# A change to a kernel

A Trainium2 kernel in raw Bass. Each change is traced through the code before it is run; then its result is given, and at the end why.

## The inputs

The reference program's inputs, by name, type and shape:

~~~text
L0_attn_x: float32 [1, 2048, 128]
L0_attn_Wq: float32 [128, 128]
L0_attn_bq: float32 [128]
L0_attn_Wk: float32 [128, 128]
L0_attn_bk: float32 [128]
L0_attn_Wv: float32 [128, 128]
L0_attn_bv: float32 [128]
L0_attn_Wo: float32 [128, 128]
L0_attn_bo: float32 [128]
L0_attn_Wpk: float32 [128, 128]
L0_attn_bpk: float32 [128]
L0_attn_Wpq: float32 [128, 128]
L0_attn_bpq: float32 [128]
L0_attn_rel_emb: float32 [128, 128]
L0_ffn_q_nw: float32 [255, 128]
L0_ffn_q_nb: float32 [255]
L0_ffn_q_w1: float32 [256, 128, 16]
L0_ffn_q_b1: float32 [256, 16]
L0_ffn_q_w2: float32 [256, 16, 128]
L0_ffn_q_b2: float32 [256, 128]
L0_ffn_k_nw: float32 [255, 128]
L0_ffn_k_nb: float32 [255]
L0_ffn_k_w1: float32 [256, 128, 16]
L0_ffn_k_b1: float32 [256, 16]
L0_ffn_k_w2: float32 [256, 16, 128]
L0_ffn_k_b2: float32 [256, 128]
L0_ffn_v_nw: float32 [255, 128]
L0_ffn_v_nb: float32 [255]
L0_ffn_v_w1: float32 [256, 128, 16]
L0_ffn_v_b1: float32 [256, 16]
L0_ffn_v_w2: float32 [256, 16, 128]
L0_ffn_v_b2: float32 [256, 128]
L0_ffn_f_nw: float32 [255, 128]
L0_ffn_f_nb: float32 [255]
L0_ffn_f_w1: float32 [256, 128, 16]
L0_ffn_f_b1: float32 [256, 16]
L0_ffn_f_w2: float32 [256, 16, 128]
L0_ffn_f_b2: float32 [256, 128]
L0_c: float32 [1, 128]
L0_wmod: float32 [128, 768]
~~~

## The kernel

This version passes the check below. Parts that the changes do not touch are left out, as marked.

~~~python
from contextlib import ExitStack
import numpy as np
import concourse.bass as bass
from concourse import mybir
ALU = mybir.AluOpType
ACT = mybir.ActivationFunctionType
AX = mybir.AxisListType
F32 = mybir.dt.float32
BF16 = mybir.dt.bfloat16
I32 = mybir.dt.int32
P = 128
D = 128
T = 2048
NT = T // P
BANK = 512
NB = T // BANK
H = 16
DK = D // H
SPAN = 64
R = 2 * SPAN
SCALE = float((3 * DK) ** -0.5)
# ... lines 22 to 24 left out
ROW_QK = len(PART_A) * DK
# ... lines 26 to 40 left out
    _, left, right = near_far(i)
    pieces = [(True, *left), (False, *right)]
    total = sum(b - a for _, a, b in pieces)
    size = total // FU
# ... lines 45 to 54 left out
FU = 4
# ... lines 56 to 58 left out
N_A = N_C2P + N_WIN + N_FAR + 1
RING = 3
# ... lines 61 to 64 left out
def setup_phase(nc, a, keep, scratch):
    x_nat, ident, modc, x_all = keep["x_nat"], keep["ident"], keep["modc"], None
    with ExitStack() as ctx:
        def sb(name, shape, dt=F32):
            return ctx.enter_context(nc.sbuf_tensor(name, shape, dt))
        def sem(name):
            return keep["semaphores"].enter_context(nc.semaphore(name))
# ... lines 72 to 100 left out
        mod_ps, xt_ps, pos_ps, qk_ps, aux_ps, v_ps, wo_ps = (
            sem(n) for n in ("mod_ps", "xt_ps", "pos_ps", "qk_ps", "aux_ps", "v_ps", "wo_ps"))
        xn_ok, hT_ok, pos_ok, q_ok, k_ok, ends_ok, wog_ok, v_ok, mod_ok = (
            sem(n) for n in ("xn_ok", "hT_ok", "pos_ok", "su_q_ok", "su_k_ok", "ends_ok", "wog_ok", "v_ok", "mod_ok"))
        ext_ok, q_parts, k_parts, k_left, aux_ok, aux_parts, stored = (
            sem(n) for n in ("ext_ok", "q_parts", "k_parts", "k_left", "aux_ok", "aux_parts", "stored"))
        var_ok, rstd_ok = sem("var_ok"), sem("rstd_ok")
        block = ctx.enter_context(nc.Block())
# ... lines 109 to 328 left out
def attention_phase(nc, keep, scratch):
    ident = keep["ident"]
    with ExitStack() as ctx:
        def sb(name, shape, dt=F32):
            return ctx.enter_context(nc.sbuf_tensor(name, shape, dt))
        def sem(name):
            return keep["semaphores"].enter_context(nc.semaphore(name))
        ring = ctx.enter_context(nc.psum_tensor("at_ring", [P, RING, BANK], F32))
        scores = ctx.enter_context(nc.psum_tensor("at_scores", [P, 2, 2, BANK], F32))
# ... lines 338 to 350 left out
        prob = sb("at_prob", [P, 4, 2 * BANK])
# ... lines 352 to 357 left out
        made, v_ok = sem("at_made"), sem("vh_ok")
# ... lines 359 to 361 left out
        score, exped, pv, ctx_kept = (sem(n) for n in ("score", "exped", "pv", "ctx_kept"))
        ctx_out = [sem("ctx_out0"), sem("ctx_out1")]
        block = ctx.enter_context(nc.Block())
# ... lines 365 to 380 left out
        def iterations(eng, run):
            run(0, 0, None, 1)
            run(1, 1, 0, 0)
            with eng.Fori(0, H // 2 - 2) as pair:
                run(2 * pair + 2, 0, 2 * pair + 1, 1)
                run(2 * pair + 3, 1, 2 * pair + 2, 0)
            run(H - 2, 0, H - 3, 1)
            run(H - 1, 1, H - 2, 0)
            run(None, 0, H - 1, 1)
# ... lines 390 to 470 left out
            def run(ha, pa, hb, pb):
                if ha is None:
                    return
                if not (isinstance(ha, int) and ha == 0):
                    mask_classes(ha)
                if not isinstance(ha, int) or ha > 1:
                    pool.wait_ge(pv, (ha - 1) * N_B)
                nc.gpsimd.tensor_copy(vh[:, pa, :, 0:DK], keep["v_all"][:, :, bass.ds(ha * DK, DK)]).then_inc(v_ok, 1)
            iterations(pool, run)
        @block.tensor
        def _(pe):
# ... lines 482 to 545 left out
            def scores_b(hb, pb, n):
                j, half = divmod(n, 2)
# ... lines 548 to 555 left out
                for b in range(2):
                    bank = scores[:, half, b, :]
                    i = first = 4 * (2 * half + b)
                    while i < first + 4:
# ... lines 560 to 574 left out
                        else:
# ... lines 576 to 578 left out
                            last = nc.tensor.matmul(bank[:, o:o + P * (e - i)],
                                                    (lb if i > j else rb)[:, pb, P * j:P * (j + 1)],
                                                    qb[:, pb, P * i:P * e], start=True, stop=True,
                                                    skip_group_check=True)
                            i = e
                last.then_inc(score, 1)
            def values_b(hb, pb, n):
                j, half = divmod(n, 2)
# ... lines 587 to 591 left out
                for b in range(2):
                    g = 2 * half + b
                    last = nc.tensor.matmul(ctx_ps[32 * g:32 * (g + 1), :], vh[:, pb, j, :],
                                            prob[:, n % 4, b * BANK:(b + 1) * BANK], start=(j == 0), stop=(j == NT - 1),
                                            skip_group_check=True)
                last.then_inc(pv, 1)
            def run(ha, pa, hb, pb):
                for kind, n in merged(ha, hb):
                    if kind == "a":
                        unit_a(ha, pa, n)
                    else:
                        scores_b(hb, pb, n)
                        if n > 1:
                            values_b(hb, pb, n - 2)
                if hb is not None:
                    values_b(hb, pb, N_B - 2)
                    values_b(hb, pb, N_B - 1)
            iterations(pe, run)
        @block.scalar
        def _(act):
            def run(ha, pa, hb, pb):
                for kind, n in merged(ha, hb):
# ... lines 614 to 621 left out
                    elif n < N_C2P:
                        act.wait_ge(unit, ha * (N_A - 1) + pos + 1)
                        half, qh, g = n // 4, n // 2 % 2, n % 2
# ... lines 625 to 639 left out
        def _(dve):
            nc.vector.memset(mx[:], -3.0e38).then_inc(cleared, 1)
            dve.wait_ge(cleared, 1)
            def run(ha, pa, hb, pb):
                if ha is not None:
# ... lines 645 to 664 left out
                    turned, left = ring[0:NT, (N_A - 1) % RING, 0:P], mleft[:, pa, :]
# ... lines 666 to 682 left out
    (step, _), _ = rows.ap
    return bass.AP(rows.tensor, rows.offset, [[1, CL], [step, DK], [1, TABW]])
def repeated(rows):
    (step, _), _ = rows.ap
# ... lines 687 to 690 left out
def output_phase(nc, keep, scratch):
    with ExitStack() as ctx:
        def sb(name, shape, dt=F32):
            return ctx.enter_context(nc.sbuf_tensor(name, shape, dt))
        def sem(name):
            return keep["semaphores"].enter_context(nc.semaphore(name))
        PART = T // DK
        ps = ctx.enter_context(nc.psum_tensor("ou_ps", [P, 8, BANK], F32))
        ctxT = sb("ou_ctxT", [P, T])
        den = sb("ou_den", [P, PART])
        spread = sb("ou_spread", [P, DK, H, DK])
        ones_row = sb("ou_ones", [1, P])
        loaded, made, inverse, bias_ps, biased, spread_ps, normed, out_ps, added = (
            sem(n) for n in ("ou_loaded", "ou_made", "inverse", "bias_ps", "ou_biased", "spread_ps", "normed",
                             "out_ps", "added"))
        block = ctx.enter_context(nc.Block())
        @block.sync
        def _(sp):
            den_src, ctx_src = scratch["ctx"][:, DK, :], scratch["ctx"][:, 0:DK, :]
            (head, _), (one, _) = den_src.ap
            sp.dma_start(den[:], bass.AP(den_src.tensor, den_src.offset, [[head, H], [PART * one, DK], [one, PART]])
                         ).then_inc(loaded, 16)
            for b in range(NB):
                cols = slice(b * BANK, (b + 1) * BANK)
                sp.dma_start(ctxT[:, cols], ctx_src[:, :, cols]).then_inc(loaded, 16)
        @block.gpsimd
        def _(pool):
            nc.gpsimd.memset(ones_row[:], 1.0).then_inc(made, 1)
            nc.gpsimd.memset(spread[:], 1.0).then_inc(made, 1)
            pool.wait_ge(made, 2)
            for n, sign in enumerate((1, -1)):
                nc.gpsimd.affine_select(out=spread[:], in_=spread[:], compare_op=ALU.is_ge, fill=0.0, base=0,
                                        pattern=[[-sign, DK], [-sign * DK, H], [0, DK]], channel_multiplier=sign
                                        ).then_inc(made, 1)
                pool.wait_ge(made, 3 + n)
        @block.tensor
        def _(pe):
# ... lines 728 to 731 left out
            for c in range(DK):
                b, half = divmod(c, 2)
# ... lines 734 to 746 left out
        def _(dve):
            dve.wait_ge(bias_ps, 1)
            nc.vector.tensor_tensor(keep["x_nat"][:], keep["x_nat"][:], ps[:, 4:5, 0:D].to_broadcast([P, NT, D]), ALU.add
                                    ).then_inc(biased, 1)
# ... lines 751 to 763 left out
NODES = 2 ** DEPTH - 1
LEAVES = 2 ** DEPTH
LW = 16
W1, W2, B1, B2 = 0, LW * D, 2 * LW * D, 2 * LW * D + LW
LEAF_ROW = B2 + D
SCALE_F = float(D ** -0.5)
def norm_phase(nc, a, keep):
    x_nat, ident, modc = keep["x_nat"], keep["ident"], keep["modc"]
    xf, xfT = keep["xf"], keep["xfT"]
    with ExitStack() as ctx:
        def sb(name, shape, dt=F32):
            return ctx.enter_context(nc.sbuf_tensor(name, shape, dt))
        def sem(name):
            return keep["semaphores"].enter_context(nc.semaphore(name))
# ... lines 778 to 784 left out
        rows_ps, vec, var_ok, rstd_ok, pooled, turned = (
            sem(n) for n in ("rows_ps", "no_vec", "no_var_ok", "no_rstd_ok", "pooled", "turned"))
        xf_ok, xfT_ok, nodes_in = sem("xf_ok"), sem("xfT_ok"), sem("nodes_in")
        block = ctx.enter_context(nc.Block())
        @block.sync
        def _(sp):
            nodes, n_loads = keep["nodes"], 0
            for n, tree in enumerate("qkvf"):
                sp.dma_start(nodes["nw"][:, n, :], a[f"{tree}_nwT"]).then_inc(nodes_in, 16)
                for c, size in enumerate(NODE_CHUNK):
                    sp.dma_start(nodes["nb"][0:size, n, c:c + 1], a[f"{tree}_nb"][c * P:c * P + size, :]
                                 ).then_inc(nodes_in, 16)
            for c, size in enumerate(NODE_CHUNK):
                sp.dma_start(nodes["paths"][0:size, c, :], a["paths"][c * P:c * P + size, :]).then_inc(nodes_in, 16)
            sp.dma_start(nodes["turns"][:], a["turns"]).then_inc(nodes_in, 16)
            sp.dma_start(nodes["number"][:], a["number"]).then_inc(nodes_in, 16)
            sp.wait_ge(nodes_in, 16 * (3 * 4 + 4))
        @block.gpsimd
        def _(pool):
# ... lines 804 to 820 left out
        def _(pe):
            for n, col in enumerate((4, 3)):
                last = nc.tensor.matmul(ps[:, 0, n * D:(n + 1) * D], modc[:, col:col + 1].to_broadcast([P, P]),
                                        ident[:], start=True, stop=True)
            last.then_inc(rows_ps, 1)
            for t in range(NT):
                pe.wait_ge(xf_ok, t + 1)
                last = nc.tensor.transpose(ps[:, 4 + t // 4, t % 4 * P:(t % 4 + 1) * P], xf[:, t, :], ident[:])
                if t % 4 == 3:
                    last.then_inc(turned, 1)
        @block.vector
        def _(dve):
# ... lines 833 to 838 left out
            def statistics(x, r):
                for t in range(NT):
                    ins = nc.vector.bn_stats(stats[:, t, :], x[:, t, :])
                step(ins)
                for t in range(NT):
                    ins = nc.vector.bn_aggr(mv[:, r, t, :], stats[:, t, :])
# ... lines 845 to 849 left out
            for t in range(NT):
                ins = nc.vector.tensor_scalar(h2[:, t, :], x_nat[:, t, :], mv[:, 0, t, 0:1], rstd[:, 0, t:t + 1],
# ... lines 852 to 863 left out
SLOTS = 4
NODE_CHUNK = (P, NODES - P)
def leaves_phase(nc, a, trees, keep, out=None):
    tag, N = trees[0], len(trees)
    ident, x, srcT, nodes, leaf = keep["ident"], keep["xf"], keep["xfT"], keep["nodes"], keep["leaf"]
    tree_no = ["qkvf".index(tree) for tree in trees]
    assert NT == SLOTS * NB and BANK == SLOTS * P
    with ExitStack() as ctx:
        def sb(name, shape, dt=F32):
            return ctx.enter_context(nc.sbuf_tensor(f"le_{tag}_{name}", shape, dt))
        def sem(name):
            return keep["semaphores"].enter_context(nc.semaphore(f"le_{tag}_{name}"))
# ... lines 876 to 878 left out
        ROUTE, NAMED = SLOTS, SLOTS + 2
        BACK = SLOTS
        rows = sb("rows", [P, SLOTS, LEAF_ROW])
        index = sb("index", [P, SLOTS], I32)
        prod1 = sb("prod1", [P, LW, D])
        prod2 = sb("prod2", [P, SLOTS, LW, D])
        hid = sb("hid", [P, SLOTS, 3, LW])
        went = sb("went", [P, 2, BANK], BF16)
        hit = sb("hit", [P, 2, BANK], BF16)
        if out is not None:
            mixT = sb("mixT", [P, SLOTS, D])
            outs = sb("outs", [P, SLOTS, D])
        gathered, summed, kept = sems("gathered"), sems("summed"), sems("kept")
        if out is not None:
            finished, stored = sems("finished"), sems("stored")
            back = sem("back")
        indexed, asked, multiplied, reduced, biased, active, scaled, b2_read = (
            sem(n) for n in ("indexed", "asked", "multiplied", "reduced", "biased", "active", "scaled", "b2_read"))
        logits, decided, counted, found, named, routed = (
            sem(n) for n in ("logits", "decided", "counted", "found", "named", "routed"))
        block = ctx.enter_context(nc.Block())
        def lots(eng, run, first=None):
# ... lines 901 to 914 left out
        def _(pool):
            def run(n, k, uses, _lot, _next):
                pool.wait_ge(routed, uses + 1)
                for s in range(SLOTS):
                    pool.wait_ge(scaled, SLOTS * uses + s + 1)
                    pool.wait_ge(b2_read, SLOTS * uses + s + 1)
                    nc.gpsimd.tensor_copy(index[:, s:s + 1], leaf[:, tree_no[n], bass.ds(tile_of(k, s), 1)]
                                          ).then_inc(indexed, 1)
                    pool.wait_ge(indexed, SLOTS * uses + s + 1)
                    pool.sem_inc(asked, 1)
                    nc.gpsimd.indirect_dma_start(rows[:, s, :], None, a[f"{trees[n]}_leaves"],
                                                 bass.IndirectOffsetOnAxis(ap=index[:, s:s + 1], axis=0)
                                                 ).then_inc(gathered[s], 16)
            lots(pool, run)
        @block.vector
        def _(dve):
            def decide(n, lot):
                dve.wait_ge(logits, lot + 1)
                for c, size in enumerate(NODE_CHUNK):
                    nc.vector.tensor_scalar(went[0:size, c, :], ps[0:size, ROUTE + c, :],
                                            nodes["nb"][0:size, tree_no[n], c:c + 1], 0.0, ALU.add, ALU.is_gt
                                            ).then_inc(decided, 1)
            def find(lot):
                dve.wait_ge(counted, lot + 1)
                for c in range(2):
                    nc.vector.tensor_scalar(hit[:, c, :], ps[:, ROUTE + c, :], nodes["turns"][:, c:c + 1], None,
                                            ALU.is_equal).then_inc(found, 1)
            def keep_leaves(n, b, lot):
                dve.wait_ge(named, lot + 1)
                nc.vector.tensor_copy(leaf[:, tree_no[n], bass.ds(SLOTS * b, SLOTS)], ps[:, NAMED, 0:SLOTS]
                                      ).then_inc(routed, 1)
# ... lines 946 to 949 left out
            def hidden(n, k, uses, s):
                row, item = rows[:, s, :], SLOTS * uses + s
                dve.wait_ge(gathered[s], 16 * uses + 16)
                nc.vector.tensor_tensor(prod1[:], row[:, W1:W2].rearrange("p (l d) -> p l d", d=D),
                                        x[:, bass.ds(tile_of(k, s), 1), :].to_broadcast([P, LW, D]), ALU.mult
                                        ).then_inc(multiplied, 1)
                dve.wait_ge(multiplied, item + 1)
                nc.vector.tensor_reduce(hid[:, s, 0, :], prod1[:], AX.X, ALU.add).then_inc(reduced, 1)
                dve.wait_ge(reduced, item + 1)
                nc.vector.tensor_tensor(hid[:, s, 1, :], hid[:, s, 0, :], row[:, B1:B2], ALU.add).then_inc(biased, 1)
                if out is None:
                    dve.wait_ge(biased, item + 1)
                    nc.vector.tensor_scalar(hid[:, s, 2, :], hid[:, s, 1, :], 0.0, None, ALU.max).then_inc(active, 1)
            def run(n, k, uses, lot, nxt):
                hidden(n, k, uses, 0)
                hidden(n, k, uses, 1)
                if nxt is not None:
                    decide(nxt, lot)
                hidden(n, k, uses, 2)
                if nxt is not None:
                    find(lot)
                hidden(n, k, uses, 3)
                if nxt is not None:
                    keep_leaves(nxt, k, lot)
            lots(dve, run, first)
        @block.scalar
        def _(act):
            act.sem_inc(scaled, SLOTS)
            for s in range(SLOTS):
                act.sem_inc(kept[s], 1)
                if out is not None:
                    act.sem_inc(finished[s], 1)
                    act.sem_inc(stored[s], 1)
            def scale(uses, s):
                item = SLOTS * uses + s
                if out is not None:
                    act.wait_ge(biased, item + 1)
                    nc.scalar.activation(hid[:, s, 2, :], hid[:, s, 1, :], ACT.Gelu).then_inc(active, 1)
                act.wait_ge(active, item + 1)
                for l in range(LW):
                    ins = nc.scalar.mul(prod2[:, s, l, :], rows[:, s, W2 + l * D:W2 + (l + 1) * D],
                                        hid[:, s, 2, l:l + 1])
                ins.then_inc(scaled, 1)
            def keep_sum(n, k, uses, s):
                act.wait_ge(summed[s], uses + 1)
                if out is not None:
                    nc.scalar.mul(mixT[:, s, :], ps[:, s, 0:D], keep["modc"][:, 5:6]).then_inc(kept[s], 1)
                else:
                    nc.scalar.copy(keep["qkvT"][:, n, bass.ds(tile_of(k, s) * P, P)], ps[:, s, 0:D]
                                   ).then_inc(kept[s], 1)
            def finish(uses, s):
                act.wait_ge(back, SLOTS * uses + s + 1)
                act.wait_ge(stored[s], 16 * uses + 1)
                nc.scalar.copy(outs[:, s, :], ps[:, BACK + s, 0:D]).then_inc(finished[s], 1)
# ... lines 1004 to 1012 left out
            def run(n, k, uses, _lot, _next):
                for s in range(SLOTS):
                    scale(uses, s)
                    end_of(n, k, uses, s)
                if out is None:
                    keep_sum(n, k, uses, SLOTS - 1)
# ... lines 1019 to 1024 left out
        def _(pe):
            pe.sem_inc(b2_read, SLOTS)
            def decide(n, b, lot):
                if not (isinstance(lot, int) and lot == 0):
                    pe.wait_ge(found, 2 * lot)
                for c, size in enumerate(NODE_CHUNK):
                    last = nc.tensor.matmul(ps[0:size, ROUTE + c, :], nodes["nw"][:, tree_no[n], c * P:c * P + size],
                                            srcT[:, bass.ds(b * BANK, BANK)], start=True, stop=True)
                last.then_inc(logits, 1)
            def count(lot):
                pe.wait_ge(decided, 2 * (lot + 1))
                for c in range(2):
                    for m, size in enumerate(NODE_CHUNK):
                        last = nc.tensor.matmul(ps[:, ROUTE + c, :], nodes["paths"][0:size, m, c * P:(c + 1) * P],
                                                went[0:size, m, :], start=(m == 0), stop=(m == 1))
                last.then_inc(counted, 1)
            def name(lot):
                pe.wait_ge(found, 2 * (lot + 1))
                if not (isinstance(lot, int) and lot == 0):
                    pe.wait_ge(routed, lot)
                for s in range(SLOTS):
                    for c in range(2):
                        last = nc.tensor.matmul(ps[:, NAMED, s:s + 1], hit[:, c, s * P:(s + 1) * P],
                                                nodes["number"][:, c:c + 1], start=(c == 0), stop=(c == 1),
                                                skip_group_check=True)
                last.then_inc(named, 1)
            def first(b):
                decide(0, b, b)
                count(b)
                name(b)
            def total(k, uses, s):
                item = SLOTS * uses + s
                pe.wait_ge(gathered[s], 16 * uses + 16)
                pe.wait_ge(kept[s], uses + 1)
                o = ps[:, s, 0:D]
                nc.tensor.matmul(o, rows[:, s, B2:B2 + D], ident[:], is_transpose=True, start=True, stop=False
                                 ).then_inc(b2_read, 1)
                pe.wait_ge(scaled, SLOTS + item + 1)
                for l in range(LW):
                    end = nc.tensor.matmul(o, prod2[:, s, l, :], ident[:], is_transpose=True, start=False,
                                           stop=(out is None and l == LW - 1))
                if out is not None:
                    end = nc.tensor.matmul(o, ident[:], keep["xfT"][:, bass.ds(tile_of(k, s) * P, P)],
                                           start=False, stop=True)
                end.then_inc(summed[s], 1)
            def turn_back(k, uses, s):
                pe.wait_ge(kept[s], uses + 2)
                pe.wait_ge(finished[s], uses + 1)
                o = ps[:, BACK + s, 0:D]
                nc.tensor.matmul(o, mixT[:, s, :], ident[:], is_transpose=True, start=True, stop=False)
                nc.tensor.matmul(o, ident[:], keep["x_nat"][:, bass.ds(tile_of(k, s), 1), :].rearrange("p a d -> p (a d)"),
                                 start=False, stop=True).then_inc(back, 1)
            def run(n, k, uses, lot, nxt):
                if nxt is not None:
                    decide(nxt, k, lot)
                for s in range(SLOTS):
                    total(k, uses, s)
                    if out is not None and s >= 1:
                        turn_back(k, uses, s - 1)
                    elif out is not None and not (isinstance(k, int) and k == 0):
                        turn_back(k - 1, uses - 1, SLOTS - 1)
                    if nxt is not None and s == 0:
                        count(lot)
                    if nxt is not None and s == 1:
                        name(lot)
            lots(pe, run, first)
            if out is not None:
                turn_back(NB - 1, NB - 1, SLOTS - 1)
        if out is not None:
            @block.sync
            def _(sp):
                def run(n, k, uses, _lot, _next):
                    for s in range(SLOTS):
                        sp.wait_ge(finished[s], uses + 2)
                        sp.dma_start(out[0, bass.ds(tile_of(k, s) * P, P), :], outs[:, s, :]).then_inc(stored[s], 16)
# ... lines 1100 to 1142 stand in the diff
                if g >= 2:
                    pe.wait_ge(v_ok, g - 1)
                for s in range(4):
                    t = 4 * g + s
# ... lines 1147 to 1241 stand in the diff
            return ctx.enter_context(nc.sbuf_tensor(name, shape, dt))
        keep["xf"] = sb("xf", [P, NT, D])
        keep["xfT"] = sb("xfT", [P, T])
        keep["qkvT"] = sb("qkvT", [P, 3, T])
        keep["leaf"] = sb("leaf", [P, 4, NT], I32)
        keep["nodes"] = {
            "nw": sb("nodes_nw", [P, 4, NODES]),
            "nb": sb("nodes_nb", [P, 4, 2]),
            "paths": sb("nodes_paths", [P, 2, LEAVES], BF16),
            "turns": sb("nodes_turns", [P, 2]),
            "number": sb("nodes_number", [P, 2], BF16),
# ... lines 1253 to 1260 stand in the diff
            return ctx.enter_context(nc.sbuf_tensor(name, shape, dt))
        keep = {
            "semaphores": ctx,
            "x_nat": sb("x_nat", [P, NT, D]),
            "ident": sb("ident", [P, P]),
            "modc": sb("modc", [P, 8]),
            "woT": sb("woT", [P, D]),
            "bo_row": sb("bo_row", [1, D]),
        }
        scratch = {
            "ext": nc.dram_tensor("ext_scratch", [2, P, EXT], F32, kind="Internal").ap(),
            "qk": nc.dram_tensor("qk_scratch", [2, P, T], F32, kind="Internal").ap(),
            "qst": nc.dram_tensor("q_stack", [H, ROW_M, T], BF16, kind="Internal").ap(),
            "klst": nc.dram_tensor("k_left_stack", [H, ROWS, T], BF16, kind="Internal").ap(),
            "krst": nc.dram_tensor("k_right_stack", [H, ROWS - ROW_QK, T], BF16, kind="Internal").ap(),
            "ctx": nc.dram_tensor("context", [H, DK + 1, T], F32, kind="Internal").ap(),
        }
        with ExitStack() as inner:
            keep["v_all"] = inner.enter_context(nc.sbuf_tensor("v_all", [P, NT, D], F32))
            setup_phase(nc, a, keep, scratch)
            attention_phase(nc, keep, scratch)
        output_phase(nc, keep, scratch)
        feed_forward_phase(nc, a, keep, out)
_OUT = (1, T, D)
def path_constants():
    paths = np.zeros((NODES, LEAVES), np.float32)
    turns = np.zeros((LEAVES, 1), np.float32)
    for leaf in range(LEAVES):
        for level in range(DEPTH):
            right = leaf >> (DEPTH - 1 - level) & 1
            paths[2 ** level - 1 + (leaf >> (DEPTH - level)), leaf] = 1 if right else -1
            turns[leaf] += right
    number = np.arange(LEAVES, dtype=np.float32).reshape(2, P).T
    return paths, np.ascontiguousarray(turns.reshape(2, P).T), np.ascontiguousarray(number)
def kernel(**inputs):
    import concourse.bacc as _bacc
    import ml_dtypes as _ml
    from concourse.bass_utils import run_bass_kernel_spmd as _run
    def given(name):
        return np.asarray(inputs[f"L0_{name}"])
    lay = {"x": given("attn_x"), "wmod": given("wmod"), "Wo": given("attn_Wo")}
    for w in ("Wq", "Wk", "Wv", "Wpk", "Wpq"):
        lay[w + "T"] = given("attn_" + w).T
    lay["relT"] = given("attn_rel_emb").T
    lay["relT_rev"] = given("attn_rel_emb")[::-1].T
    lay["c"] = given("c").reshape(D, 1)
    for b in ("bq", "bk", "bpk", "bpq", "bo"):
        lay[b] = given("attn_" + b).reshape(D, 1)
    lay["bv"] = given("attn_bv").reshape(1, D)
    for tree in "qkvf":
        w1, b1, w2, b2 = (given(f"ffn_{tree}_{n}") for n in ("w1", "b1", "w2", "b2"))
        lay[f"{tree}_leaves"] = np.concatenate(
            [w1.transpose(0, 2, 1).reshape(LEAVES, LW * D), w2.reshape(LEAVES, LW * D), b1, b2], axis=1)
        lay[f"{tree}_nwT"] = given(f"ffn_{tree}_nw").T
        lay[f"{tree}_nb"] = given(f"ffn_{tree}_nb").reshape(NODES, 1)
    paths, turns, number = path_constants()
    lay["paths"], lay["turns"], lay["number"] = paths.astype(_ml.bfloat16), turns, number.astype(_ml.bfloat16)
    nc = _bacc.Bacc("TRN2", target_bir_lowering=False, num_devices=1)
    arrays, a = {}, {}
    for name, value in lay.items():
        arrays[f"in_{name}"] = value = np.ascontiguousarray(value)
        a[name] = nc.dram_tensor(f"in_{name}", value.shape, mybir.dt.from_np(value.dtype), kind="ExternalInput").ap()
# ... lines 1323 to 1326 left out
~~~

## The check

Each version is built for the chip and then run in the instruction-level simulator with its race detector on. The run must end, and the outputs must be finite and agree with the reference within bounds. A version can fail by a data race, a semaphore race, a deadlock, NaN or inf, wrong values, a read of memory that it has not written, or a refusal by the build. The simulator fills memory that was never written with NaN and refuses most reads of bytes that still belong to an earlier tile.

## Change 1, to the kernel above

~~~diff
--- before.py
+++ after.py
@@ -1100,43 +1100,97 @@
                 lots(sp, run)
                 for s in range(SLOTS):
                     sp.wait_ge(stored[s], 16 * NB + 1)
-def attend_phase(nc, keep):
-    ident, qkvT, xf, xfT = keep["ident"], keep["qkvT"], keep["xf"], keep["xfT"]
+NS = 3
+def mix_phase(nc, a, keep, out):
+    ident, qkvT, xf, xfT, nodes = keep["ident"], keep["qkvT"], keep["xf"], keep["xfT"], keep["nodes"]
+    MIX, ROUTE, HIDDEN, SCALE, END = 1, 2, 4, 5, 6
+    F = 3
     with ExitStack() as ctx:
         def sb(name, shape, dt=F32):
-            return ctx.enter_context(nc.sbuf_tensor(f"fa_{name}", shape, dt))
+            return ctx.enter_context(nc.sbuf_tensor(f"mi_{name}", shape, dt))
         def sem(name):
-            return keep["semaphores"].enter_context(nc.semaphore(f"fa_{name}"))
-        scores = ctx.enter_context(nc.psum_tensor("fa_scores", [P, NB, BANK], F32))
-        turn = ctx.enter_context(nc.psum_tensor("fa_turn", [P, 2, BANK], F32))
-        mixed = ctx.enter_context(nc.psum_tensor("fa_mixed", [P, 2, BANK], F32))
+            return keep["semaphores"].enter_context(nc.semaphore(f"mi_{name}"))
+        scores = ctx.enter_context(nc.psum_tensor("mi_scores", [P, NB, BANK], F32))
+        turn = ctx.enter_context(nc.psum_tensor("mi_turn", [P, 2, BANK], F32))
+        mixed = ctx.enter_context(nc.psum_tensor("mi_mixed", [P, BANK], F32))
+        leaf_sum, leaf_back, y_ps = (mixed[:, n * D:(n + 1) * D] for n in range(3))
+        routing = ctx.enter_context(nc.psum_tensor("mi_routing", [P, BANK], F32))
+        yT_ps, count_ps, node_ps, named_ps = (routing[:, 0:P], routing[:, 0:2 * P], routing[:, P:3 * P],
+                                              routing[:, 3 * P:3 * P + 1])
         v = sb("v", [P, NT, D])
-        q = sb("q", [P, 2, P])
-        prob = sb("prob", [P, 2, T])
-        probT = sb("probT", [P, 2, NT, P])
-        top = sb("top", [P, 2, 4])
-        den = sb("den", [P, 2, 2])
-        v_ps, v_ok, q_ok, scored, half_max, max_ok, neg_ok, exped, turned, kept_act, kept_dve, mixed_ok, inv_ok, y_ok = (
-            sem(n) for n in ("v_ps", "v_ok", "q_ok", "scored", "half_max", "max_ok", "neg_ok", "exped", "turned",
-                             "kept_act", "kept_dve", "mixed", "inv_ok", "y_ok"))
-        yT_ps, yT_ok = sem("yT_ps"), sem("yT_ok")
+        q = sb("q", [P, NS, P])
+        prob = sb("prob", [P, NS, T])
+        probT = sb("probT", [P, NT, P])
+        top = sb("top", [P, NS, 4])
+        y = sb("y", [P, NS, D])
+        den = sb("den", [P, NS, 2])
+        went = sb("went", [P, 2, P], BF16)
+        hit = sb("hit", [P, 2, P], BF16)
+        index = sb("index", [P, NS], I32)
+        rows = sb("rows", [P, NS, LEAF_ROW])
+        b2 = sb("b2", [P, NS, D])
+        prod1 = sb("prod1", [P, LW, D])
+        prod2 = sb("prod2", [P, NS, LW, D])
+        hid = sb("hid", [P, NS, 3, LW])
+        mixT = sb("mixT", [P, NS, D])
+        outs = sb("outs", [P, NS, D])
+        v_ps, v_ok = sem("v_ps"), sem("v_ok")
+        q_ok, scored, half_max, max_ok, neg_ok, exped = (
+            sem(n) for n in ("q_ok", "scored", "half_max", "max_ok", "neg_ok", "exped"))
+        turned, kept_act, kept_dve, mixed_ok, inv_ok, y_ok = (
+            sem(n) for n in ("turned", "kept_act", "kept_dve", "mixed_ok", "inv_ok", "y_ok"))
+        yT_turned, yT_kept, logits, decided, counted, found, named, routed, asked = (
+            sem(n) for n in ("yT_turned", "yT_kept", "logits", "decided", "counted", "found", "named", "routed",
+                             "asked"))
+        multiplied, reduced, biased, active, scaled, b2_kept = (
+            sem(n) for n in ("multiplied", "reduced", "biased", "active", "scaled", "b2_kept"))
+        summed, sum_kept, back, finished = (sem(n) for n in ("summed", "sum_kept", "back", "finished"))
+        gathered, stored = ([sem(f"{n}{s}") for s in range(NS)] for n in ("gathered", "stored"))
         block = ctx.enter_context(nc.Block())
-        def iterations(eng, run):
-            run(0, 0, None, 1)
-            with eng.Fori(0, NT // 2 - 1) as pair:
-                run(2 * pair + 1, 1, 2 * pair, 0)
-                run(2 * pair + 2, 0, 2 * pair + 1, 1)
-            run(NT - 1, 1, NT - 2, 0)
-            run(None, 0, NT - 1, 1)
+        def steps(eng, run):
+            for c in range(END):
+                run(0, c)
+            whole = (NT - END) // NS
+            with eng.Fori(0, whole) as g:
+                for c in range(END, END + NS):
+                    run(g, c)
+            for c in range(END + NS * whole, NT + END):
+                run(0, c)
+        def tile(g, c, stage):
+            t = c - stage
+            if isinstance(g, int) and not 0 <= t < NT:
+                return None, None
+            return NS * g + t, t % NS
+        def uses(g, c, stage):
+            return g + (c - stage) // NS
         @block.gpsimd
         def _(pool):
-            def run(i, p, _j, _p):
-                if i is None:
-                    return
-                if not isinstance(i, int) or i > 1:
-                    pool.wait_ge(scored, NB * (i - 1))
-                nc.gpsimd.tensor_copy(q[:, p, :], qkvT[:, 0, bass.ds(i * P, P)]).then_inc(q_ok, 1)
-            iterations(pool, run)
+            nc.gpsimd.tensor_copy(q[:, 0, :], qkvT[:, 0, 0:P]).then_inc(q_ok, 1)
+            def run(g, c):
+                i, p = tile(g, c, -1)
+                if i is not None:
+                    if c + 1 >= NS:
+                        pool.wait_ge(scored, NB * (i - NS + 1))
+                    pool.sem_inc(asked, 1)
+                    nc.gpsimd.tensor_copy(q[:, p, :], qkvT[:, 0, bass.ds(i * P, P)]).then_inc(q_ok, 1)
+                i, p = tile(g, c, ROUTE)
+                if i is not None:
+                    pool.wait_ge(routed, i + 1)
+                    if c - ROUTE >= NS:
+                        pool.wait_ge(scaled, i - NS + 1)
+                        pool.wait_ge(b2_kept, i - NS + 1)
+                    pool.sem_inc(asked, 1)
+                    nc.gpsimd.indirect_dma_start(rows[:, p, :], None, a["f_leaves"],
+                                                 bass.IndirectOffsetOnAxis(ap=index[:, p:p + 1], axis=0)
+                                                 ).then_inc(gathered[p], 16)
+                i, p = tile(g, c, HIDDEN)
+                if i is not None:
+                    pool.wait_ge(gathered[p], 16 * uses(g, c, HIDDEN) + 16)
+                    if isinstance(g, int) and i >= NS:
+                        pool.wait_ge(summed, i - NS + 1)
+                    pool.sem_inc(asked, 1)
+                    nc.gpsimd.tensor_copy(b2[:, p, :], rows[:, p, B2:B2 + D]).then_inc(b2_kept, 1)
+            steps(pool, run)
         @block.tensor
         def _(pe):
             for g in range(4):
@@ -1147,95 +1201,225 @@
                     last = nc.tensor.transpose(turn[:, g % 2, s * P:(s + 1) * P], qkvT[:, 2, t * P:(t + 1) * P], ident[:])
                 last.then_inc(v_ps, 1)
             pe.wait_ge(v_ok, 4)
-            def run(i, p, j, pj):
+            def score(i, p, half):
+                for b in (2 * half, 2 * half + 1):
+                    nc.tensor.matmul(scores[:, b, :], q[:, p, :], qkvT[:, 1, b * BANK:(b + 1) * BANK],
+                                     start=True, stop=True).then_inc(scored, 1)
+            def turn_group(j, p, g):
+                if g >= 2:
+                    pe.wait_ge(kept_act, 2 * j + g - 1)
+                elif not (isinstance(j, int) and j == 0):
+                    pe.wait_ge(kept_dve, 2 * j)
+                for s in range(4):
+                    t = 4 * g + s
+                    last = nc.tensor.transpose(turn[:, g % 2, s * P:(s + 1) * P], prob[:, p, t * P:(t + 1) * P], ident[:])
+                last.then_inc(turned, 1)
+            def mix_group(j, g):
+                pe.wait_ge(kept_act if g < 2 else kept_dve, 2 * j + g % 2 + 1)
+                for s in range(4):
+                    t = 4 * g + s
+                    last = nc.tensor.matmul(y_ps, probT[:, t, :], v[:, t, :], start=(t == 0), stop=(t == NT - 1),
+                                            skip_group_check=True)
+                if g == 3:
+                    last.then_inc(mixed_ok, 1)
+            def run(g, c):
+                i, p = tile(g, c, 0)
+                j, pj = tile(g, c, MIX)
+                r, pr = tile(g, c, ROUTE)
+                e, pe_ = tile(g, c, END)
                 if i is not None:
                     pe.wait_ge(q_ok, i + 1)
-                    pe.wait_ge(exped, i)
-                    for b in range(NB):
-                        nc.tensor.matmul(scores[:, b, :], q[:, p, :], qkvT[:, 1, b * BANK:(b + 1) * BANK],
-                                         start=True, stop=True).then_inc(scored, 1)
+                    if c >= 1:
+                        pe.wait_ge(exped, i)
+                    score(i, p, 0)
+                if e is not None:
+                    if r is not None:
+                        pe.wait_ge(y_ok, r + 1)
+                    elif e >= 1:
+                        pe.wait_ge(finished, e)
+                    pe.wait_ge(scaled, e + 1)
+                    pe.wait_ge(b2_kept, e + 1)
+                    for l in range(LW):
+                        nc.tensor.matmul(leaf_sum, prod2[:, pe_, l, :], ident[:], is_transpose=True,
+                                         start=(l == 0), stop=False, skip_group_check=True)
+                    nc.tensor.matmul(leaf_sum, b2[:, pe_, :], ident[:], is_transpose=True, start=False, stop=False,
+                                     skip_group_check=True)
+                    nc.tensor.matmul(leaf_sum, ident[:], xfT[:, bass.ds(e * P, P)], start=False, stop=True,
+                                     skip_group_check=True).then_inc(summed, 1)
+                if r is not None:
+                    pe.wait_ge(y_ok, r + 1)
+                    if c - ROUTE >= 1:
+                        pe.wait_ge(routed, r)
+                    nc.tensor.transpose(yT_ps, y[:, pr, :], ident[:]).then_inc(yT_turned, 1)
+                if i is not None:
+                    score(i, p, 1)
+                if r is not None:
+                    pe.wait_ge(yT_kept, r + 1)
+                    for m, size in enumerate(NODE_CHUNK):
+                        last = nc.tensor.matmul(node_ps[0:size, m * P:(m + 1) * P], nodes["nw"][:, F, m * P:m * P + size],
+                                                xfT[:, bass.ds(r * P, P)], start=True, stop=True, skip_group_check=True)
+                    last.then_inc(logits, 1)
                 if j is not None:
                     pe.wait_ge(exped, j + 1)
-                    for g in range(4):
-                        if g < 2:
-                            pe.wait_ge(kept_dve, 2 * j)
-                        else:
-                            pe.wait_ge(kept_act, 2 * j + g - 1)
-                        for s in range(4):
-                            t = 4 * g + s
-                            last = nc.tensor.transpose(turn[:, g % 2, s * P:(s + 1) * P], prob[:, pj, t * P:(t + 1) * P],
-                                                       ident[:])
-                        last.then_inc(turned, 1)
-                    pe.wait_ge(y_ok, j)
-                    for t in range(NT):
-                        if t % 4 == 0:
-                            g = t // 4
-                            pe.wait_ge(kept_act if g < 2 else kept_dve, 2 * j + g % 2 + 1)
-                        last = nc.tensor.matmul(mixed[:, pj, 0:D], probT[:, pj, t, :], v[:, t, :],
-                                                start=(t == 0), stop=(t == NT - 1))
-                    last.then_inc(mixed_ok, 1)
-            iterations(pe, run)
-            for g in range(4):
-                pe.wait_ge(y_ok, NT)
-                for s in range(4):
-                    t = 4 * g + s
-                    last = nc.tensor.transpose(scores[:, g, s * P:(s + 1) * P], xf[:, t, :], ident[:])
-                last.then_inc(yT_ps, 1)
+                    turn_group(j, pj, 0)
+                    turn_group(j, pj, 1)
+                if e is not None:
+                    pe.wait_ge(sum_kept, e + 1)
+                    nc.tensor.matmul(leaf_back, mixT[:, pe_, :], ident[:], is_transpose=True, start=True, stop=False,
+                                     skip_group_check=True)
+                    nc.tensor.matmul(leaf_back, ident[:],
+                                     keep["x_nat"][:, bass.ds(e, 1), :].rearrange("p a d -> p (a d)"),
+                                     start=False, stop=True, skip_group_check=True).then_inc(back, 1)
+                if r is not None:
+                    pe.wait_ge(decided, 2 * r + 2)
+                    for n in range(2):
+                        for m, size in enumerate(NODE_CHUNK):
+                            last = nc.tensor.matmul(count_ps[:, n * P:(n + 1) * P],
+                                                    nodes["paths"][0:size, m, n * P:(n + 1) * P], went[0:size, m, :],
+                                                    start=(m == 0), stop=(m == 1), skip_group_check=True)
+                    last.then_inc(counted, 1)
+                if j is not None:
+                    turn_group(j, pj, 2)
+                    if e is not None:
+                        pe.wait_ge(finished, e + 1)
+                    elif c - MIX >= 1:
+                        pe.wait_ge(y_ok, j)
+                    mix_group(j, 0)
+                    turn_group(j, pj, 3)
+                    mix_group(j, 1)
+                if r is not None:
+                    pe.wait_ge(found, 2 * r + 2)
+                    for m in range(2):
+                        last = nc.tensor.matmul(named_ps, hit[:, m, :], nodes["number"][:, m:m + 1],
+                                                start=(m == 0), stop=(m == 1), skip_group_check=True)
+                    last.then_inc(named, 1)
+                if j is not None:
+                    mix_group(j, 2)
+                    mix_group(j, 3)
+            steps(pe, run)
         @block.scalar
         def _(act):
-            def run(i, p, j, pj):
+            for s in range(NS):
+                act.sem_inc(stored[s], 16)
+            def scale(k, p, ls):
+                for l in ls:
+                    ins = nc.scalar.mul(prod2[:, p, l, :], rows[:, p, W2 + l * D:W2 + (l + 1) * D],
+                                        hid[:, p, 2, l:l + 1])
+                if ls[-1] == LW - 1:
+                    ins.then_inc(scaled, 1)
+            def run(g, c):
+                i, p = tile(g, c, 0)
+                j, _pj = tile(g, c, MIX)
+                r, _pr = tile(g, c, ROUTE)
+                k, pk = tile(g, c, SCALE)
+                e, pe_ = tile(g, c, END)
+                if k is not None:
+                    act.wait_ge(biased, k + 1)
+                    nc.scalar.activation(hid[:, pk, 2, :], hid[:, pk, 1, :], ACT.Gelu).then_inc(active, 1)
+                    act.wait_ge(active, k + 1)
+                    scale(k, pk, range(LW * 3 // 4))
+                if r is not None:
+                    act.wait_ge(yT_turned, r + 1)
+                    nc.scalar.copy(xfT[:, bass.ds(r * P, P)], yT_ps).then_inc(yT_kept, 1)
+                if e is not None:
+                    act.wait_ge(summed, e + 1)
+                    nc.scalar.mul(mixT[:, pe_, :], leaf_sum, keep["modc"][:, 5:6]).then_inc(sum_kept, 1)
+                if k is not None:
+                    scale(k, pk, range(LW * 3 // 4, LW))
                 if j is not None:
-                    for g in range(2):
-                        act.wait_ge(turned, 4 * j + g + 1)
-                        if g == 0:
-                            act.wait_ge(mixed_ok, j)
-                        nc.scalar.copy(probT[:, pj, 4 * g:4 * g + 4, :].rearrange("p s q -> p (s q)"), turn[:, g, :]
+                    for n in range(2):
+                        act.wait_ge(turned, 4 * j + n + 1)
+                        nc.scalar.copy(probT[:, 4 * n:4 * n + 4, :].rearrange("p s q -> p (s q)"), turn[:, n, :]
                                        ).then_inc(kept_act, 1)
+                if e is not None:
+                    act.wait_ge(back, e + 1)
+                    act.wait_ge(stored[pe_], 16 * uses(g, c, END) + 16)
+                    nc.scalar.copy(outs[:, pe_, :], leaf_back).then_inc(finished, 1)
                 if i is not None:
                     act.wait_ge(neg_ok, i + 1)
-                    if not isinstance(i, int) or i > 1:
-                        act.wait_ge(turned, 4 * (i - 1))
-                        act.wait_ge(y_ok, i - 1)
+                    if c >= NS:
+                        act.wait_ge(turned, 4 * (i - NS + 1))
+                        act.wait_ge(y_ok, i - NS + 1)
                     nc.scalar.activation(prob[:, p, :], scores[:].rearrange("p b k -> p (b k)"), ACT.Exp,
                                          bias=top[:, p, 3:4], scale=SCALE_F, accum_out=den[:, p, 0:1]).then_inc(exped, 1)
-            iterations(act, run)
+            steps(act, run)
         @block.vector
         def _(dve):
             for g in range(4):
                 dve.wait_ge(v_ps, g + 1)
                 nc.vector.tensor_copy(v[:, 4 * g:4 * g + 4, :].rearrange("p s d -> p (s d)"), turn[:, g % 2, :]
                                       ).then_inc(v_ok, 1)
-            def run(i, p, j, pj):
+            def top_of(i, p, half):
+                dve.wait_ge(scored, NB * i + 2 * half + 2)
+                nc.vector.tensor_reduce(top[:, p, half:half + 1], scores[:, 2 * half:2 * half + 2, :], AX.XY,
+                                        ALU.max).then_inc(half_max, 1)
+            def run(g, c):
+                i, p = tile(g, c, 0)
+                j, pj = tile(g, c, MIX)
+                r, pr = tile(g, c, ROUTE)
+                h, ph = tile(g, c, HIDDEN)
+                if h is not None:
+                    dve.wait_ge(gathered[ph], 16 * uses(g, c, HIDDEN) + 16)
+                    nc.vector.tensor_tensor(prod1[:], rows[:, ph, W1:W2].rearrange("p (l d) -> p l d", d=D),
+                                            y[:, ph:ph + 1, :].to_broadcast([P, LW, D]), ALU.mult
+                                            ).then_inc(multiplied, 1)
                 if i is not None:
-                    if not isinstance(i, int) or i > 1:
-                        dve.wait_ge(exped, i - 1)
-                    for half in range(2):
-                        dve.wait_ge(scored, NB * i + 2 * half + 2)
-                        nc.vector.tensor_reduce(top[:, p, half:half + 1], scores[:, 2 * half:2 * half + 2, :], AX.XY,
-                                                ALU.max).then_inc(half_max, 1)
+                    if c >= NS:
+                        dve.wait_ge(exped, i - NS + 1)
+                    top_of(i, p, 0)
+                if h is not None:
+                    dve.wait_ge(multiplied, h + 1)
+                    nc.vector.tensor_reduce(hid[:, ph, 0, :], prod1[:], AX.X, ALU.add).then_inc(reduced, 1)
+                if r is not None:
+                    dve.wait_ge(logits, r + 1)
+                    for m, size in enumerate(NODE_CHUNK):
+                        nc.vector.tensor_scalar(went[0:size, m, :], node_ps[0:size, m * P:(m + 1) * P],
+                                                nodes["nb"][0:size, F, m:m + 1], 0.0, ALU.add, ALU.is_gt
+                                                ).then_inc(decided, 1)
+                if i is not None:
+                    top_of(i, p, 1)
+                if h is not None:
+                    dve.wait_ge(reduced, h + 1)
+                    nc.vector.tensor_tensor(hid[:, ph, 1, :], hid[:, ph, 0, :], rows[:, ph, B1:B2], ALU.add
+                                            ).then_inc(biased, 1)
+                if i is not None:
                     dve.wait_ge(half_max, 2 * i + 2)
                     nc.vector.tensor_tensor(top[:, p, 2:3], top[:, p, 0:1], top[:, p, 1:2], ALU.max).then_inc(max_ok, 1)
                     dve.wait_ge(max_ok, i + 1)
                     nc.vector.tensor_scalar(top[:, p, 3:4], top[:, p, 2:3], -SCALE_F, None, ALU.mult).then_inc(neg_ok, 1)
+                if r is not None:
+                    dve.wait_ge(counted, r + 1)
+                    for m in range(2):
+                        nc.vector.tensor_scalar(hit[:, m, :], count_ps[:, m * P:(m + 1) * P], nodes["turns"][:, m:m + 1],
+                                                None, ALU.is_equal).then_inc(found, 1)
                 if j is not None:
-                    for g in range(2, 4):
-                        dve.wait_ge(turned, 4 * j + g + 1)
-                        if g == 2:
-                            dve.wait_ge(mixed_ok, j)
-                        nc.vector.tensor_copy(probT[:, pj, 4 * g:4 * g + 4, :].rearrange("p s q -> p (s q)"),
-                                              turn[:, g - 2, :]).then_inc(kept_dve, 1)
-                    dve.wait_ge(exped, j + 1)
+                    for n in range(2, 4):
+                        dve.wait_ge(turned, 4 * j + n + 1)
+                        nc.vector.tensor_copy(probT[:, 4 * n:4 * n + 4, :].rearrange("p s q -> p (s q)"),
+                                              turn[:, n - 2, :]).then_inc(kept_dve, 1)
+                if r is not None:
+                    dve.wait_ge(named, r + 1)
+                    if c - ROUTE >= NS:
+                        dve.wait_ge(gathered[pr], 16 * uses(g, c, ROUTE))
+                    nc.vector.tensor_copy(index[:, pr:pr + 1], named_ps).then_inc(routed, 1)
+                if j is not None:
                     nc.vector.reciprocal(den[:, pj, 1:2], den[:, pj, 0:1]).then_inc(inv_ok, 1)
                     dve.wait_ge(inv_ok, j + 1)
                     dve.wait_ge(mixed_ok, j + 1)
-                    tile = xf[:, bass.ds(j, 1), :].rearrange("p a d -> p (a d)")
-                    nc.vector.scalar_tensor_tensor(out=tile, in0=mixed[:, pj, 0:D], scalar=den[:, pj, 1:2], in1=tile,
+                    nc.vector.scalar_tensor_tensor(out=y[:, pj, :], in0=y_ps, scalar=den[:, pj, 1:2],
+                                                   in1=xf[:, bass.ds(j, 1), :].rearrange("p a d -> p (a d)"),
                                                    op0=ALU.mult, op1=ALU.add).then_inc(y_ok, 1)
-            iterations(dve, run)
-            for g in range(4):
-                dve.wait_ge(yT_ps, g + 1)
-                nc.vector.tensor_copy(xfT[:, g * BANK:(g + 1) * BANK], scores[:, g, :]).then_inc(yT_ok, 1)
-            dve.wait_ge(yT_ok, 4)
+            steps(dve, run)
+        @block.sync
+        def _(sp):
+            def run(g, c):
+                e, pe_ = tile(g, c, END)
+                if e is not None:
+                    sp.wait_ge(finished, e + 1)
+                    sp.dma_start(out[0, bass.ds(e * P, P), :], outs[:, pe_, :]).then_inc(stored[pe_], 16)
+            steps(sp, run)
+            for s in range(NS):
+                sp.wait_ge(stored[s], 16 + 16 * len(range(s, NT, NS)))
 def feed_forward_phase(nc, a, keep, out):
     with ExitStack() as ctx:
         def sb(name, shape, dt=F32):
@@ -1253,8 +1437,7 @@
         }
         norm_phase(nc, a, keep)
         leaves_phase(nc, a, ("q", "k", "v"), keep)
-        attend_phase(nc, keep)
-        leaves_phase(nc, a, ("f",), keep, out)
+        mix_phase(nc, a, keep, out)
 def adaln_block(nc, a, out):
     with ExitStack() as ctx:
         def sb(name, shape, dt=F32):
~~~

### Trace

1. Hunks in order.
 - `attend_phase` becomes `mix_phase`. PSUM is `mi_scores` (4 banks), `mi_turn` (2), `mi_mixed` (1: leaf_sum, leaf_back, y_ps) and `mi_routing` (1: yT, count, node, named). Slots go to NS=3, and probT becomes single.
 - `steps`, `tile` and `uses` replace `iterations`. The stages are q −1, score 0, MIX 1, ROUTE 2, HIDDEN 4, SCALE 5 and END 6.
 - Pool does the q copy, the gather and the b2 copy.
 - PE interleaves scores, leaf sum, routing, transposes and mix.
 - ACT does scale, yT copy, mixT, probT halves, outs and Exp.
 - DVE does hidden, maxima, routing decisions, probT halves, index and y.
 - SP stores. The f-tree `leaves_phase` call is removed.

2. Loop arithmetic. `whole = (16-6)//3 = 3`, so the prologue is c=0..5, the loop covers effective c=6..14, and the tail is c=15..21. In the loop the largest q tile is 14+1=15 and the smallest END tile is 0, so the missing range test for a register g is harmless. Slots `t % 3` and `uses = g+(c-stage)//3` agree with tile 3g+c−stage. The tail begins with q tile 16, which yields None.

3. Space. PSUM is 4+2+1+1 = 8 banks, exactly full. SBUF: rows 50 KiB, prob 24, prod2 24, v 8, probT 8, prod1 8 and about 9 of small buffers give roughly 131 KiB, on about 56 KiB kept. That is some 187 KiB of about 208. Semaphores: 39 new ones replace 16 for attention and 35 for the f tree, so the number falls.

4. Mixed bank. Can PE write leaf_sum while DVE reads y_ps? At step c, r=c−2 and the last mixed tile is c−2; `pe.wait_ge(y_ok, r + 1)` orders it. ACT reads leaf_sum before `sum_kept`, which PE awaits before leaf_back. ACT reads leaf_back before `finished, e + 1`, which precedes `mix_group(j, 0)`. At c=17 j is None, so nothing awaits finished 12 there; c=18 has r None and awaits `finished, e` = 12. At c=17 itself, finished 11 was awaited at c=16 and y_ok 16 at c=17. No ACT read meets a DVE read here either, since leaf work lies between y_ok of one tile and the next mix.

5. Accumulation in that bank. A start clears the bank's written bits, as the Trainium skill's PSUM page says. y_ps starts at t=0 and continues through four mix groups; between them PE writes only turn and routing. leaf_sum is 16 transposes, b2 and xfT without another mixed write between. leaf_back starts after leaf_sum ended. These are fp32 transposes, so that page's warning about 1- or 2-byte transposes does not apply.

6. Routing bank. yT (0:128) follows `routed, r`; nodes (128:384) follow `yT_kept`; count (0:256) overlays both after `decided, 2r+2`; named (384) follows `found, 2r+2`. Each reader finishes before PE writes the bank again. The starts of separate groups fall after earlier groups completed. The second node chunk has 127 rows, and went is written and read on exactly those rows.

7. Scores and turn. `exped, i` guards the score banks; `top_of(i,0)` reads banks 0–1 while PE writes 2–3. turn group 0 awaits kept_dve 2j, group 2 awaits kept_act 2j+1 and group 3 awaits 2j+2. Group 1 is covered by the 2j wait of group 0. For j=0 the v copies ended at `v_ok, 4`.

8. probT is single and the `mixed_ok, j` waits before its writes are gone. Can ACT overwrite probT while the previous mix reads it? ACT awaits `turned, 4j+1`, incremented by a PE transpose issued after `mix_group(j-1, 3)`. The Trainium skill's TensorE page states that matmuls start and complete in program order, so that increment covers the old reads. DVE's half awaits turned 4j+3, later still. Mix groups read after kept_act 2j+1, 2j+2 and kept_dve 2j+1, 2j+2.

9. prob, den, top and q. Exp of tile i awaits turned 4(i−2), hence the transposes of tile i−3, and y_ok i−2, hence its den read. The reciprocal lost its `exped` wait, but DVE has passed turned 4j+3, which PE increments after `exped, j + 1`. top awaits exped i−2. q tile 3 at c=2 awaits scored 4; tile i awaits 4(i−2), the full scores of i−3.

10. b2 looks worst: `if isinstance(g, int) and i >= NS` drops the summed wait inside the loop, where tiles 3..10 reuse slots. At step c Pool writes tile c−4 over tile c−7, read by PE's leaf_sum at step c−1. Earlier in the same Pool step stands `pool.wait_ge(routed, i + 1)` for tile c−2. DVE increments it after `named`, and PE issues that named matmul at step c, after the leaf sums of tiles c−7 and c−6. PE's completion order covers the read. In the tail, where r becomes None from c=18, g is the integer 0: i=14 awaits summed 12, which covers tile 11.

11. rows and index. The gather of tile i awaits scaled i−2 and b2_kept i−2. Scaled follows Gelu, which follows biased, so DVE's W1 and B1 reads are over too. The index slot is rewritten after `gathered[pr], 16*(r//3)`; for r=3 that is 16, the gather of tile 0. Only one gather is in flight per semaphore.

12. hid, prod2, y, mixT and outs. hid is reached only after gathered, behind scaled of h−3. prod2 of tile k replaces tile k−3, whose sum ACT awaited two steps before. y of j=h+3 replaces tile h at the end of the step whose beginning multiplied it, with `multiplied, h + 1` awaited between. DVE's read of y is ordered after its write through y_ok, PE, named, routed and gathered. prod1 is rewritten after DVE awaited reduced. mixT is reused after `back`. outs: stored starts at 16, tile 0 needs 16, tile 3 needs 32; the final waits are 16+16·6 for slot 0 and 16+16·5 for the others.

13. Deadlock at a middle step c=8. PE: score half, leaf sum of tile 2 (scaled 3 from ACT step 7, b2_kept 3 from Pool step 6), yT, second half, nodes, turns, leaf_back, count, turn 2, finished, mix. ACT: first scale of tile 3 (biased at DVE step 7), yT, mixT, rest of scale, probT, outs, Exp. DVE: gathered of tile 4, issued at Pool step 6, then the first half's maximum, went, the second half's maximum, found, probT, index and y. Pool's gather of tile 6 awaits scaled 4, which ACT gives at step 8 without needing Pool's step 8. No wait points back, and the first steps skip exactly the waits whose tile does not exist.

14. Values and operands. Hidden reads y as the updated xf was read before; residuals use xfT rewritten per tile by ACT and x_nat. y's operation has one PSUM input, and Pool touches only SBUF. named_ps is cast to int32 as the leaf copy was.

15. Weighing. No fault was found. The riskiest access is Pool's b2 copy in the loop without a summed wait, closed by `pool.wait_ge(routed, i + 1)` through named and PE order; the single probT comes next, closed by `turned`. The remaining doubt is a race detector stricter about such transitive orders. The forecast is that it passes.

Verdict before the run: it passes the check (chance of passing: 86 in 100).

### Result

The version passed the check.

## Why change 1 passed

A near version failed with a data race:

~~~text
RaceCondition: Single-core race (core 0)
WRITE(mi_b2) without proper synchronization with prior op READ(mi_b2) which is PE instruction #10334, but this WRITE is only synchronized with PE instructions through #10317.
Prior Instruction I-10384 :  PE Matmult out=[dt.float32@mi_mixed_set:[[512, 128], [1, 128]]] in=[dt.float32@ident_set:[[128, 128], [1, 128]], dt.float32@mi_b2_set:[[384, 128], [1, 128]]] start_tensor_calc=False stop_tensor_calc=False is_transpose=True tile_size=(128, 128) tile_position=(0, 0) 
[cut]
~~~

From that version to this one (the hunks that bear on the fault; 5 others are left out):

~~~diff
--- before.py
+++ after.py
@@ -1185,4 +1187,7 @@
                 if i is not None:
                     pool.wait_ge(gathered[p], 16 * uses(g, c, HIDDEN) + 16)
+                    if isinstance(g, int) and i >= NS:
+                        pool.wait_ge(summed, i - NS + 1)
+                    pool.sem_inc(asked, 1)
                     nc.gpsimd.tensor_copy(b2[:, p, :], rows[:, p, B2:B2 + D]).then_inc(b2_kept, 1)
             steps(pool, run)
~~~

The weakest place is Pool's reuse of a `b2` slot. Tile i overwrites tile i−3, which PE reads in its leaf sum. In the loop no `summed` wait runs, yet `pool.wait_ge(routed, i + 1)` earlier in the same Pool step covers that read. Its chain runs through PE's `named` matmul, issued after the leaf sum, and DVE's index copy. The Trainium skill's TensorE page says matmuls complete in program order.

From c=18 the ROUTE tile is None, so the last such wait is for `routed` 16 at c=17. It still covers tile 14's write at c=18, because tile 11's sum precedes the `named` of PE step 17. At c=19 tile 15 overwrites tile 12, whose sum stands in PE step 18. Only `pool.wait_ge(summed, i - NS + 1)`, here 13, orders that pair.

The near version lacked this wait, and the message fits: Pool is synchronized through #10317, while the read is #10334. The difference of 17 matches sixteen `prod2` transposes and then the `b2` one, so #10317 is likely the last `named` matmul. The tile numbers are likely, as the message does not print them. The deciding rule comes from code and message: a slot's overwrite needs a wait or barrier that reaches a last reader on another engine. Whether the near version goes wrong on a chip is not run.

The trace in hindsight. The forecast was right. Step 10 decided it: it named the `b2` reuse, closed the loop by `routed` through PE order, and saw that "r becomes None from c=18". Its example, "i=14 awaits summed 12", is correct, but `routed` 16 already covers that write; the wait that matters is i=15 on `summed` 13, which the step did not work out. The doubt in step 15 about a detector stricter on transitive orders is settled for this run: the loop's chain was accepted. Step 8's reuse of the single `probT` passed as well. No step that bears on the result rested on left-out lines; step 3's count of 35 leans on the helper `sems`, which is not printed.

To carry over. When a software-pipelined loop protects a slot's reuse by another stage's wait, check the drain steps where that stage has no tile left: an overwrite that the earlier waits no longer cover needs a wait or barrier of its own that reaches a last reader on another engine.
